# A change to a kernel

A Trainium2 kernel in raw Bass. Each change is traced through the code before it is run; then its result is given, and at the end why.

## The inputs

From the reference program:

~~~python
kernel_name = 'mk_cond_resid_d2_seqx_r4_6b83bc'
~~~

The reference program's inputs, by name, type and shape:

~~~text
x: float32 [16, 256, 256]
cond_8: float32 [16, 8]
L0_cond_W_up: float32 [8, 512, 256]
L0_cond_b_up: float32 [8, 512]
L0_cond_W_gate: float32 [8, 512, 256]
L0_cond_b_gate: float32 [8, 512]
L0_cond_W_down: float32 [8, 256, 512]
L0_cond_b_down: float32 [8, 256]
L1_cond_skill_gate: float32 [8, 256, 1024]
L1_cond_skill_up: float32 [8, 256, 1024]
L1_cond_skill_down: float32 [8, 1024, 256]
L1_cond_shared_gate: float32 [256, 1024]
L1_cond_shared_up: float32 [256, 1024]
L1_cond_shared_down: float32 [1024, 256]
~~~

## The kernel

This version passes the check below.

~~~python
from contextlib import ExitStack
import concourse.bass as bass
from concourse import mybir
P = 128
ALU = mybir.AluOpType
ACT = mybir.ActivationFunctionType
F32 = mybir.dt.float32
F32R = mybir.dt.float32r
I32 = mybir.dt.int32
U32 = mybir.dt.uint32
NUM_MOE_LAYERS = 12
MIX = 1.0 / NUM_MOE_LAYERS
PLAN = [("S", 0), ("S", 1), ("A", 0), ("A", 1), ("S", 2), ("A", 2), ("A", 3),
        ("L", 0), ("L", 1), ("B", 0), ("B", 1), ("S", 3), ("B", 2), ("B", 3)]
LAST_PLAN = [step for step in PLAN if step[0] != "L"]
NPOS = len(PLAN)
LAG = 2
GATE, UP, DOWN = range(3)
PIECES = 12
SPLIT_AT = {0: [2], 1: [3], 2: [4], 3: [5], 5: [6], 6: [7], 7: [8], 8: [9], 9: [10], 10: [11], 11: [12]}
LAST_SPLIT_AT = {0: [2], 1: [3], 2: [4], 3: [5], 4: [6], 5: [7], 6: [8], 7: [9], 8: [10], 9: [11]}
AHEAD = 1
SHARED_PIECES = 6
BLK = 32
X_BATCH, UP_BATCH, GATE_BATCH, DOWN_BATCH = 0, 1, 3, 5
BATCHES = 7
BATCH_AT = {0: 0, 1: 1, 2: 2, 3: 3, 4: 4, 6: 5, 7: 6}
def kernel_body(
    nc: bass.Bass,
    x: bass.AP,
    cond: bass.AP,
    up0_w: bass.AP,
    up0_b: bass.AP,
    gate0_w: bass.AP,
    gate0_b: bass.AP,
    down0_w: bass.AP,
    down0_b: bass.AP,
    skill_gate: bass.AP,
    skill_up: bass.AP,
    skill_down: bass.AP,
    shared_gate: bass.AP,
    shared_up: bass.AP,
    shared_down: bass.AP,
    out: bass.AP,
):
    B, S, D = x.shape
    E, H = up0_b.shape
    I = shared_gate.shape[1]
    SC, DC, HC = S // P, D // P, H // P
    HALF = I // 2
    IC = HALF // P
    assert (SC, DC, HC, IC) == (2, 2, 4, 4) and cond.shape == (B, E) and E == 8
    Q = P // BLK
    DQ, HQ = D // Q, H // Q
    def position(b, j):
        return 2 + NPOS * b + j
    def piece(b, m):
        return PIECES * b + m
    def batch(s, i):
        return BATCHES * s + i
    ctx = ExitStack()
    with ctx:
        def sb(name, shape, dt=F32):
            return ctx.enter_context(nc.sbuf_tensor(name, shape, dt))
        def bank(name, shape):
            return ctx.enter_context(nc.psum_tensor(name, shape, F32))
        def sem(name):
            return ctx.enter_context(nc.semaphore(name))
        ident = sb("ident", [P, P])
        ones = sb("ones", [B, P])
        logits = sb("logits", [B, E])
        top = sb("top", [B, 8])
        top_at = sb("top_at", [B, 8], U32)
        neg_max = sb("neg_max", [B, 1])
        exps = sb("exps", [B, 8])
        exp_sum = sb("exp_sum", [B, 1])
        exp_inv = sb("exp_inv", [B, 1])
        probs = sb("probs", [B, 2])
        pair_sum = sb("pair_sum", [B, 1])
        pair_inv = sb("pair_inv", [B, 1])
        pair_w = sb("pair_w", [B, 2])
        pair_w2 = sb("pair_w2", [B, 2])
        choice = sb("choice", [B, 2])
        choice_diag = sb("choice_diag", [B, B, 2])
        weight = sb("weight", [B, 2])
        weight_diag = sb("weight_diag", [B, B, 2])
        route = sb("route", [P, B, 2])
        expert = sb("expert", [P, B, 2], I32)
        bias_rows = sb("bias_rows", [E * HC, 2, P])
        bias_down_rows = sb("bias_down_rows", [E, D])
        bias_up = sb("bias_up", [P, E * HC])
        bias_gate = sb("bias_gate", [P, E * HC])
        bias_down = sb("bias_down", [P, E * DC])
        x_raw = sb("x_raw", [P, S // BLK, DQ])
        up0_raw = sb("up0_raw", [P, H // BLK, DQ])
        gate0_raw = sb("gate0_raw", [P, H // BLK, DQ])
        down0_raw = sb("down0_raw", [P, D // BLK, HQ])
        turned = [sb(f"turned{r}", [P, H]) for r in range(2)]
        xT = sb("xT", [P, DC, S])
        xT_hi, xT_lo = sb("xT_hi", [P, DC, S], F32R), sb("xT_lo", [P, DC, S], F32R)
        up0_hi, up0_lo = sb("up0_hi", [P, DC, H], F32R), sb("up0_lo", [P, DC, H], F32R)
        gate0_hi, gate0_lo = sb("gate0_hi", [P, DC, H], F32R), sb("gate0_lo", [P, DC, H], F32R)
        down0_hi, down0_lo = sb("down0_hi", [P, HC, D], F32R), sb("down0_lo", [P, HC, D], F32R)
        x1T = sb("x1T", [P, DC, S])
        x1_hi, x1_lo = sb("x1_hi", [P, DC, S], F32R), sb("x1_lo", [P, DC, S], F32R)
        raw = [[sb(f"raw{r}_{k}", [P, DC * HALF]) for k in ("gate", "up", "down")] for r in range(2)]
        w_hi = [[sb(f"w_hi{r}_{k}", [P, DC * HALF], F32R) for k in ("gate", "up", "down")] for r in range(4)]
        w_lo = [[sb(f"w_lo{r}_{k}", [P, DC * HALF], F32R) for k in ("gate", "up", "down")] for r in range(4)]
        act_out = sb("act_out", [P, 2, 2, S])
        hidden = sb("hidden", [P, 2, 2, S])
        h_hi = [sb(f"h_hi{r}", [P, 2, S], F32R) for r in range(2)]
        h_lo = [sb(f"h_lo{r}", [P, 2, S], F32R) for r in range(2)]
        y = sb("y", [P, SC, D])
        gate_ps = [bank(f"gate_ps{r}", [P, 2, S]) for r in range(2)]
        up_ps = [bank(f"up_ps{r}", [P, 2, S]) for r in range(2)]
        sum0_ps = [bank(f"sum0_ps{r}", [P, 512]) for r in range(2)]
        out_ps = [bank(f"out_ps{r}", [P, 512]) for r in range(2)]
        s_ident0 = sem("ident_zeroed")
        s_ident = sem("ident_ready")
        s_cond = sem("cond_loaded")
        s_bias = sem("bias_loaded")
        s_chain = sem("vector_chain")
        s_top = sem("top_ready")
        s_exp = sem("exps_ready")
        s_top_at = sem("top_at_ready")
        s_diag = sem("choice_diag_ready")
        s_spread = sem("choices_spread")
        s_wdiag = sem("weight_diag_ready")
        s_wspread = sem("weights_spread")
        s_expert = sem("experts_ready")
        s_biasT = sem("bias_transposed")
        s_x = sem("x_loaded")
        s_w0 = [sem(f"layer0_{k}_loaded") for k in ("gate", "up", "down")]
        s_raw = [[sem(f"raw{r}_{k}_loaded") for k in ("gate", "up", "down")] for r in range(2)]
        s_tr = sem("batch_transposed")
        s_tr_hi = sem("batch_hi_ready")
        s_tr_lo = sem("batch_lo_ready")
        s_shared_hi = sem("shared_piece_hi_ready")
        s_shared_lo = sem("shared_piece_lo_ready")
        s_w_hi = sem("piece_hi_ready")
        s_w_lo = sem("piece_lo_ready")
        s_up0 = sem("first_layer0_up_done")
        s_gu = sem("gate_up_done")
        s_act = sem("act_done")
        s_mul = sem("hidden_done")
        s_h_hi = sem("hidden_hi_ready")
        s_h_lo = sem("hidden_lo_ready")
        s_down = sem("down_done")
        s_act_c0 = sem("last_act_chunk0_done")
        s_mul_c0 = sem("last_hidden_chunk0_done")
        s_h_hi_c0 = sem("last_hidden_chunk0_hi_ready")
        s_h_lo_c0 = sem("last_hidden_chunk0_lo_ready")
        s_x1T = sem("x1T_ready")
        s_x1_hi = sem("x1_hi_ready")
        s_x1_lo = sem("x1_lo_ready")
        s_free = [sem(f"out_bank{r}_read") for r in range(2)]
        s_out = sem("out_stored")
        def half_of(kind, k):
            return k // 2 + (2 if kind == "S" else 0)
        def chunk(r, kind, dc, ic):
            c = dc * HALF + ic * P
            return w_hi[r][kind][:, c:c + P], w_lo[r][kind][:, c:c + P]
        def raw_order(t, kind):
            return t[:, :].rearrange("p (k a c) -> p k c a", c=DC, a=P) if kind == DOWN else t[:, :]
        def split_view(t, kind):
            return t[:, :].rearrange("p (k c a) -> p k c a", c=DC, a=P) if kind == DOWN else t[:, :]
        def sum_cols(sc):
            return out_ps[sc][:, 0:D].rearrange("p (c a) -> p c a", c=DC)
        def y_cols(sc):
            return y[:, sc, :].rearrange("p (a c) -> p c a", c=DC)
        def batch_views(i):
            flat = "p a b -> p (a b)"
            if i == X_BATCH:
                return tuple(t[:, :, :].rearrange(flat) for t in (xT, xT_hi, xT_lo))
            t = turned[i % 2]
            if i < GATE_BATCH:
                return t[:, :], up0_hi[:, i - UP_BATCH, :], up0_lo[:, i - UP_BATCH, :]
            if i < DOWN_BATCH:
                return t[:, :], gate0_hi[:, i - GATE_BATCH, :], gate0_lo[:, i - GATE_BATCH, :]
            k = 2 * (i - DOWN_BATCH)
            return (t[:, :].rearrange("p (k a c) -> p k c a", c=DC, a=P),
                    down0_hi[:, k:k + 2, :].rearrange("p k (c a) -> p k c a", c=DC),
                    down0_lo[:, k:k + 2, :].rearrange("p k (c a) -> p k c a", c=DC))
        def loop(eng, count):
            return nc.Fori(0, count, engines=(eng.engine,), hint_back_edge=True)
        block = ctx.enter_context(nc.Block())
        @block.sync
        def _(sp):
            out_rows = out.rearrange("b (c p) d -> b p c d", c=SC)
            x_blocks = x.rearrange("b (n r) (q k) -> b q r n k", r=BLK, q=Q)
            layer0_blocks = [gate0_w.rearrange("e (n r) (q k) -> e q r n k", r=BLK, q=Q),
                             up0_w.rearrange("e (n r) (q k) -> e q r n k", r=BLK, q=Q),
                             down0_w.rearrange("e (n r) (q k) -> e q r n k", r=BLK, q=Q)]
            layer0_raw = [gate0_raw, up0_raw, down0_raw]
            skill_rows = [skill_gate.rearrange("e (p c) i -> e p c i", p=P),
                          skill_up.rearrange("e (p c) i -> e p c i", p=P),
                          skill_down.rearrange("e (c p) d -> e p c d", p=P)]
            shared_rows = [shared_gate.rearrange("(p c) i -> p c i", p=P),
                           shared_up.rearrange("(p c) i -> p c i", p=P),
                           shared_down.rearrange("(c p) d -> p c d", p=P)]
            def raw_view(r, kind):
                return raw[r][kind][:, :].rearrange("p (c n) -> p c n", c=(IC if kind == DOWN else DC))
            def load_blocks(raw, blocks, at, loaded):
                for q in range(Q):
                    sp.dma_start(raw[q * BLK:(q + 1) * BLK, :, :],
                                 blocks[bass.ds(at, 1), q].rearrange("o r n k -> (o r) n k")).then_inc(loaded, 16)
            def load_x(s):
                load_blocks(x_raw, x_blocks, s, s_x)
            def load_layer0(kind, e):
                load_blocks(layer0_raw[kind], layer0_blocks[kind], e, s_w0[kind])
            def load_piece(m, e):
                h, kind = m // 3, m % 3
                k = h % 2
                rows = skill_rows[kind][bass.ds(e, 1)].rearrange("o p c n -> (o p) c n")
                part = rows[:, k * IC:(k + 1) * IC, :] if kind == DOWN else rows[:, :, k * HALF:(k + 1) * HALF]
                sp.dma_start(raw_view(h % 2, kind), part).then_inc(s_raw[h % 2][kind], 16)
            def pick(s, choice_no):
                return sp.value_load(expert[0:1, bass.ds(s, 1), choice_no:choice_no + 1].rearrange("p a b -> p (a b)"),
                                     min_val=0, max_val=E - 1)
            sp.dma_start(logits[:, :], cond[:, :]).then_inc(s_cond, 16)
            load_x(0)
            sp.dma_start(raw_view(0, GATE), shared_rows[GATE][:, :, 0:HALF]).then_inc(s_raw[0][GATE], 16)
            sp.wait_ge(s_top_at, 1)
            e_a = sp.value_load(top_at[0:1, 0:1], min_val=0, max_val=E - 1)
            for kind in (UP, GATE, DOWN):
                load_layer0(kind, e_a)
            sp.dma_start(raw_view(0, UP), shared_rows[UP][:, :, 0:HALF]).then_inc(s_raw[0][UP], 16)
            sp.dma_start(raw_view(0, DOWN), shared_rows[DOWN][:, 0:IC, :]).then_inc(s_raw[0][DOWN], 16)
            for kind in (GATE, UP):
                sp.dma_start(raw_view(1, kind), shared_rows[kind][:, :, HALF:I]).then_inc(s_raw[1][kind], 16)
            sp.dma_start(raw_view(1, DOWN), shared_rows[DOWN][:, IC:2 * IC, :]).then_inc(s_raw[1][DOWN], 16)
            sp.wait_ge(s_expert, 1)
            e_next = pick(1, 0)
            sp.wait_ge(s_tr, batch(0, X_BATCH) + 1)
            load_x(1)
            sp.wait_ge(s_shared_lo, 1)
            load_piece(0, e_a)
            for kind, last in ((UP, UP_BATCH + 1), (GATE, GATE_BATCH + 1)):
                sp.wait_ge(s_tr, batch(0, last) + 1)
                load_layer0(kind, e_next)
            for m in (1, 2):
                sp.wait_ge(s_shared_lo, m + 1)
                load_piece(m, e_a)
            sp.wait_ge(s_tr, batch(0, DOWN_BATCH + 1) + 1)
            load_layer0(DOWN, e_next)
            for m in range(3, 6):
                sp.wait_ge(s_shared_lo, m + 1)
                load_piece(m, e_a)
            e_b = pick(0, 1)
            for m in (6, 7):
                sp.wait_ge(s_w_lo, piece(0, m - 6) + 1)
                load_piece(m, e_b)
            def store(b):
                sp.wait_ge(s_free[0], b + 2)
                sp.wait_ge(s_free[1], b + 2)
                sp.dma_start(out_rows[bass.ds(b, 1)].rearrange("o p c d -> (o p) c d"), y[:, :, :]).then_inc(s_out, 16)
            def rest_of_b(b):
                e = pick(b, 1)
                for m in range(8, PIECES):
                    sp.wait_ge(s_w_lo, piece(b, m - 6) + 1)
                    load_piece(m, e)
            def sample(b, layer0):
                rest_of_b(b)
                if layer0:
                    e0 = pick(b + 2, 0)
                    sp.wait_ge(s_tr, batch(b + 1, X_BATCH) + 1)
                    load_x(b + 2)
                    sp.wait_ge(s_tr, batch(b + 1, UP_BATCH + 1) + 1)
                    load_layer0(UP, e0)
                    sp.wait_ge(s_tr, batch(b + 1, GATE_BATCH + 1) + 1)
                    load_layer0(GATE, e0)
                    sp.wait_ge(s_tr, batch(b + 1, DOWN_BATCH + 1) + 1)
                    load_layer0(DOWN, e0)
                e_first = pick(b + 1, 0)
                for m in range(6):
                    sp.wait_ge(s_w_lo, piece(b, m + 6) + 1)
                    load_piece(m, e_first)
                e_second = pick(b + 1, 1)
                sp.wait_ge(s_w_lo, piece(b + 1, 0) + 1)
                load_piece(6, e_second)
                store(b)
                sp.wait_ge(s_w_lo, piece(b + 1, AHEAD) + 1)
                load_piece(7, e_second)
            with loop(sp, B - 2) as b:
                sample(b, True)
            sample(B - 2, False)
            rest_of_b(B - 1)
            store(B - 1)
            sp.wait_ge(s_out, 16 * (B + 1))
        @block.gpsimd
        def _(pool):
            pool.sem_inc(s_out, 16)
            nc.gpsimd.memset(ident[:, :], 0.0).then_inc(s_ident0, 1)
            nc.gpsimd.memset(ones[:, :], 1.0).then_inc(s_ident, 1)
            pool.wait_ge(s_ident0, 1)
            nc.gpsimd.affine_select(out=ident[:, :], in_=ident[:, :], compare_op=ALU.not_equal, fill=1.0,
                                    base=0, pattern=[[-1, P]], channel_multiplier=1).then_inc(s_ident, 1)
            for k, bias in enumerate((up0_b, gate0_b)):
                for q in range(Q):
                    pool.dma_start(bias_rows[:, k, q * BLK:(q + 1) * BLK],
                                   bias.rearrange("e (q c r) -> q e c r", q=Q, c=HC)[q]).then_inc(s_bias, 16)
            pool.dma_start(bias_down_rows[:, :], down0_b[:, :]).then_inc(s_bias, 16)
            for m in range(SHARED_PIECES):
                half, kind = m // 3, m % 3
                pool.wait_ge(s_shared_hi, m + 1)
                nc.gpsimd.tensor_tensor(split_view(w_lo[2 + half][kind], kind), raw_order(raw[half][kind], kind),
                                        split_view(w_hi[2 + half][kind], kind).bitcast(F32),
                                        ALU.subtract).then_inc(s_shared_lo, 1)
        @block.scalar
        def _(act):
            def split_hi(m, place, nth, done):
                h, kind = m // 3 % 2, m % 3
                act.wait_ge(s_raw[h][kind], 16 * nth)
                nc.scalar.activation(split_view(w_hi[place][kind], kind), raw_order(raw[h][kind], kind),
                                     ACT.Copy).then_inc(done, 1)
            def split_hi_shared(m):
                split_hi(m, 2 + m // 3, 1, s_shared_hi)
            def split_hi_routed(b, m):
                if m >= PIECES:
                    b, m = b + 1, m - PIECES
                split_hi(m, m // 3 % 2, 2 * b + m // 6 + 2, s_w_hi)
            def transposed_hi(s, i):
                act.wait_ge(s_tr, batch(s, i) + 1)
                turned_cols, hi, _ = batch_views(i)
                nc.scalar.activation(hi, turned_cols, ACT.Copy).then_inc(s_tr_hi, 1)
            def activate(n, r, kind, k, e, first=False):
                if first:
                    act.wait_ge(s_up0, n + 1)
                else:
                    act.wait_ge(s_gu, n + 1)
                if kind == "L":
                    for c in range(2):
                        ins = nc.scalar.activation(act_out[:, r, c, :], up_ps[r][:, c, :], ACT.Silu,
                                                   bias=bias_up[:, bass.ds(e * HC + 2 * k + c, 1)])
                    ins.then_inc(s_act, 1)
                else:
                    nc.scalar.activation(act_out[:, r, :, :].rearrange("p a b -> p (a b)"),
                                         gate_ps[r][:, :, :].rearrange("p a b -> p (a b)"),
                                         ACT.Gelu_apprx_tanh).then_inc(s_act, 1)
            def hidden_hi(n, r, used=True):
                act.wait_ge(s_mul, n + 1)
                if used:
                    act.wait_ge(s_down, n - 1)
                nc.scalar.activation(h_hi[r][:, :, :].rearrange("p a b -> p (a b)"),
                                     hidden[:, r, :, :].rearrange("p a b -> p (a b)"), ACT.Copy).then_inc(s_h_hi, 1)
            def last_activate(n, r):
                act.wait_ge(s_gu, n + 1)
                for c, done in enumerate((s_act_c0, s_act)):
                    nc.scalar.activation(act_out[:, r, c, :], gate_ps[r][:, c, :],
                                         ACT.Gelu_apprx_tanh).then_inc(done, 1)
            def last_hidden_hi(n, r, b):
                act.wait_ge(s_down, n - 1)
                act.wait_ge(s_mul_c0, b + 1)
                nc.scalar.activation(h_hi[r][:, 0, :], hidden[:, r, 0, :], ACT.Copy).then_inc(s_h_hi_c0, 1)
                act.wait_ge(s_mul, n + 1)
                nc.scalar.activation(h_hi[r][:, 1, :], hidden[:, r, 1, :], ACT.Copy).then_inc(s_h_hi, 1)
            def next_x1_hi(s):
                act.wait_ge(s_x1T, s + 1)
                nc.scalar.activation(x1_hi[:, :, :].rearrange("p a b -> p (a b)"),
                                     x1T[:, :, :].rearrange("p a b -> p (a b)"), ACT.Copy).then_inc(s_x1_hi, 1)
            def evacuate(b, n_last):
                act.wait_ge(s_down, n_last + 1)
                act.wait_ge(s_out, 16 * (b + 1))
                nc.scalar.activation(y_cols(0), sum_cols(0), ACT.Copy).then_inc(s_free[0], 1)
            def pick(s):
                return act.value_load(expert[0:1, bass.ds(s, 1), 0:1].rearrange("p a b -> p (a b)"),
                                      min_val=0, max_val=E - 1)
            act.wait_ge(s_top, 1)
            nc.scalar.activation(exps[:, :], top[:, :], ACT.Exp, bias=neg_max[:, 0:1],
                                 accum_out=exp_sum[:, 0:1]).then_inc(s_exp, 1)
            nc.scalar.preload_act_table(ACT.Silu)
            transposed_hi(0, X_BATCH)
            split_hi_shared(0)
            act.wait_ge(s_expert, 1)
            e0 = pick(0)
            for i in range(UP_BATCH, GATE_BATCH + 1):
                transposed_hi(0, i)
            act.wait_ge(s_free[1], 1)
            activate(0, 0, "L", 0, e0, first=True)
            transposed_hi(0, GATE_BATCH + 1)
            activate(1, 1, "L", 1, e0, first=True)
            for i in range(DOWN_BATCH, BATCHES):
                transposed_hi(0, i)
            split_hi_shared(1)
            for k in range(2):
                hidden_hi(k, k, used=False)
            split_hi_shared(2)
            nc.scalar.preload_act_table(ACT.Gelu_apprx_tanh)
            next_x1_hi(0)
            for m in range(3, SHARED_PIECES):
                split_hi_shared(m)
            split_hi_routed(0, 0)
            with loop(act, B - 1) as b:
                e0 = pick(b + 1)
                split_hi_routed(b, AHEAD)
                for j, (kind, k) in enumerate(PLAN[:-1]):
                    n = position(b, j)
                    activate(n, j % 2, kind, k, e0)
                    hidden_hi(n, j % 2)
                    if j in BATCH_AT:
                        transposed_hi(b + 1, BATCH_AT[j])
                    for m in SPLIT_AT.get(j, ()):
                        split_hi_routed(b, m)
                n, r = position(b, NPOS - 1), (NPOS - 1) % 2
                last_activate(n, r)
                next_x1_hi(b + 1)
                last_hidden_hi(n, r, b)
                evacuate(b, n)
            b = B - 1
            split_hi_routed(b, AHEAD)
            for j, (kind, k) in enumerate(LAST_PLAN[:-1]):
                n = position(b, j)
                activate(n, j % 2, kind, k, None)
                hidden_hi(n, j % 2)
                for m in LAST_SPLIT_AT.get(j, ()):
                    split_hi_routed(b, m)
            n, r = position(b, len(LAST_PLAN) - 1), (len(LAST_PLAN) - 1) % 2
            last_activate(n, r)
            last_hidden_hi(n, r, b)
            evacuate(b, n)
        @block.vector
        def _(dve):
            def split_lo_routed(b, m):
                if m >= PIECES:
                    b, m = b + 1, m - PIECES
                h, kind = m // 3 % 2, m % 3
                dve.wait_ge(s_w_hi, piece(b, m) + 1)
                nc.vector.tensor_tensor(split_view(w_lo[h][kind], kind), raw_order(raw[h][kind], kind),
                                        split_view(w_hi[h][kind], kind).bitcast(F32),
                                        ALU.subtract).then_inc(s_w_lo, 1)
            def transpose_batch(s, i):
                if i >= 3:
                    dve.wait_ge(s_tr_lo, batch(s, i - 2) + 1)
                if i == X_BATCH:
                    dve.wait_ge(s_x, 16 * Q * (s + 1))
                    dst = xT[:, :, :].rearrange("p c (n r) -> p c n r", r=BLK)
                    src = x_raw[:, :, :].rearrange("p n (a c) -> p c n a", c=DC)
                elif i < DOWN_BATCH:
                    kind, dc = (UP, i - UP_BATCH) if i < GATE_BATCH else (GATE, i - GATE_BATCH)
                    dve.wait_ge(s_w0[kind], 16 * Q * (s + 1))
                    raw0 = up0_raw if kind == UP else gate0_raw
                    dst = turned[i % 2][:, :].rearrange("p (c q r) -> p q c r", c=HC, q=Q)
                    src = raw0[:, :, :].rearrange("p (q c) (a k) -> p k q c a", q=Q, k=DC)[:, dc]
                else:
                    dve.wait_ge(s_w0[DOWN], 16 * Q * (s + 1))
                    k = 2 * (i - DOWN_BATCH)
                    dst = turned[i % 2][:, :].rearrange("p (c n r) -> p c n r", c=2, r=BLK)
                    src = down0_raw[:, :, k * BLK:(k + 2) * BLK].rearrange("p n (c a) -> p c n a", c=2)
                nc.vector.transpose(dst, src).then_inc(s_tr, 1)
            def transposed_lo(s, i):
                dve.wait_ge(s_tr_hi, batch(s, i) + 1)
                turned_cols, hi, lo = batch_views(i)
                nc.vector.tensor_tensor(lo, turned_cols, hi.bitcast(F32), ALU.subtract).then_inc(s_tr_lo, 1)
            def multiply(n, r, kind, k, b, e, first=False):
                dve.wait_ge(s_act, n + 1)
                if first:
                    dve.wait_ge(s_gu, n + 1)
                flat = "p a b -> p (a b)"
                if kind == "L":
                    for c in range(2):
                        ins = nc.vector.scalar_tensor_tensor(
                            out=hidden[:, r, c, :], in0=gate_ps[r][:, c, :],
                            scalar=bias_gate[:, bass.ds(e * HC + 2 * k + c, 1)], in1=act_out[:, r, c, :],
                            op0=ALU.add, op1=ALU.mult)
                    ins.then_inc(s_mul, 1)
                elif kind == "S":
                    nc.vector.tensor_tensor(hidden[:, r, :, :].rearrange(flat), up_ps[r][:, :, :].rearrange(flat),
                                            act_out[:, r, :, :].rearrange(flat), ALU.mult).then_inc(s_mul, 1)
                else:
                    nc.vector.scalar_tensor_tensor(
                        out=hidden[:, r, :, :].rearrange(flat), in0=act_out[:, r, :, :].rearrange(flat),
                        scalar=route[:, bass.ds(b, 1), "AB".index(kind):"AB".index(kind) + 1].rearrange(flat),
                        in1=up_ps[r][:, :, :].rearrange(flat), op0=ALU.mult, op1=ALU.mult).then_inc(s_mul, 1)
            def hidden_lo(n, r):
                dve.wait_ge(s_h_hi, n + 1)
                flat = "p a b -> p (a b)"
                nc.vector.tensor_tensor(h_lo[r][:, :, :].rearrange(flat), hidden[:, r, :, :].rearrange(flat),
                                        h_hi[r][:, :, :].rearrange(flat).bitcast(F32), ALU.subtract).then_inc(s_h_lo, 1)
            def last_multiply(n, r, b):
                for c, (ready, value, done) in enumerate(((s_act_c0, b + 1, s_mul_c0), (s_act, n + 1, s_mul))):
                    dve.wait_ge(ready, value)
                    nc.vector.scalar_tensor_tensor(
                        out=hidden[:, r, c, :], in0=act_out[:, r, c, :],
                        scalar=route[:, bass.ds(b, 1), 1:2].rearrange("p a b -> p (a b)"),
                        in1=up_ps[r][:, c, :], op0=ALU.mult, op1=ALU.mult).then_inc(done, 1)
            def last_hidden_lo(n, r, b):
                for c, (ready, value, done) in enumerate(((s_h_hi_c0, b + 1, s_h_lo_c0), (s_h_hi, n + 1, s_h_lo))):
                    dve.wait_ge(ready, value)
                    nc.vector.tensor_tensor(h_lo[r][:, c, :], hidden[:, r, c, :], h_hi[r][:, c, :].bitcast(F32),
                                            ALU.subtract).then_inc(done, 1)
            def next_x1T(s, n, e):
                dve.wait_ge(s_down, n + 1)
                for dc in range(DC):
                    ins = nc.vector.scalar_tensor_tensor(
                        out=x1T[:, dc, :], in0=sum0_ps[dc][:, 0:S],
                        scalar=bias_down[:, bass.ds(e + dc * E, 1)],
                        in1=xT[:, dc, :], op0=ALU.add, op1=ALU.add)
                ins.then_inc(s_x1T, 1)
            def next_x1_lo(s):
                dve.wait_ge(s_x1_hi, s + 1)
                flat = "p a b -> p (a b)"
                nc.vector.tensor_tensor(x1_lo[:, :, :].rearrange(flat), x1T[:, :, :].rearrange(flat),
                                        x1_hi[:, :, :].rearrange(flat).bitcast(F32), ALU.subtract).then_inc(s_x1_lo, 1)
            def evacuate(b, n_last):
                dve.wait_ge(s_down, n_last + 1)
                dve.wait_ge(s_out, 16 * (b + 1))
                nc.vector.tensor_copy(y_cols(1), sum_cols(1)).then_inc(s_free[1], 1)
            def pick(s):
                return dve.value_load(expert[0:1, bass.ds(s, 1), 0:1].rearrange("p a b -> p (a b)"),
                                      min_val=0, max_val=E - 1)
            links = [0]
            def chained(ins):
                links[0] += 1
                ins.then_inc(s_chain, 1)
                dve.wait_ge(s_chain, links[0])
            dve.wait_ge(s_cond, 16)
            chained(nc.vector.max(top[:, :], logits[:, :]))
            nc.vector.tensor_scalar(neg_max[:, :], top[:, 0:1], -1.0, None, ALU.mult).then_inc(s_top, 1)
            nc.vector.max_index(top_at[:, :], top[:, :], logits[:, :]).then_inc(s_top_at, 1)
            dve.wait_ge(s_top_at, 1)
            chained(nc.vector.tensor_copy(choice[:, :], top_at[:, 0:2]))
            def diagonal(dst, src):
                return nc.vector.tensor_tensor(dst[:, :, :],
                                               src[:, :].rearrange("p (o c) -> p o c", o=1).to_broadcast([B, B, 2]),
                                               ident[0:B, 0:B].rearrange("p (b o) -> p b o", o=1).to_broadcast([B, B, 2]),
                                               ALU.mult)
            dve.wait_ge(s_ident, 2)
            diagonal(choice_diag, choice).then_inc(s_diag, 1)
            dve.wait_ge(s_exp, 1)
            chained(nc.vector.reciprocal(exp_inv[:, :], exp_sum[:, :]))
            dve.wait_ge(s_spread, 1)
            nc.vector.tensor_copy(expert[:, :, :].rearrange("p b c -> p (b c)"), sum0_ps[1][:, 0:2 * B]).then_inc(s_expert, 1)
            chained(nc.vector.tensor_scalar(probs[:, :], exps[:, 0:2], exp_inv[:, 0:1], None, ALU.mult))
            chained(nc.vector.tensor_tensor(pair_sum[:, :], probs[:, 0:1], probs[:, 1:2], ALU.add))
            chained(nc.vector.reciprocal(pair_inv[:, :], pair_sum[:, :]))
            chained(nc.vector.tensor_scalar(pair_w[:, :], probs[:, :], pair_inv[:, 0:1], None, ALU.mult))
            chained(nc.vector.tensor_scalar(pair_w2[:, :], pair_w[:, :], 1.0 - MIX, None, ALU.mult))
            chained(nc.vector.scalar_tensor_tensor(out=weight[:, :], in0=pair_w[:, :], scalar=MIX, in1=pair_w2[:, :],
                                                   op0=ALU.mult, op1=ALU.add))
            diagonal(weight_diag, weight).then_inc(s_wdiag, 1)
            transpose_batch(0, X_BATCH)
            transposed_lo(0, X_BATCH)
            dve.wait_ge(s_wspread, 1)
            nc.vector.tensor_copy(route[:, :, :].rearrange("p b c -> p (b c)"), out_ps[0][:, 0:2 * B]).then_inc(s_free[0], 1)
            dve.wait_ge(s_expert, 1)
            e0 = pick(0)
            for first in (UP_BATCH, GATE_BATCH):
                for i in range(first, first + 2):
                    transpose_batch(0, i)
                for i in range(first, first + 2):
                    transposed_lo(0, i)
                if first == UP_BATCH:
                    dve.wait_ge(s_biasT, 1)
                    nc.vector.tensor_copy(bias_up[:, :], out_ps[1][:, 0:E * HC])
                    nc.vector.tensor_copy(bias_gate[:, :], out_ps[1][:, P:P + E * HC])
                    nc.vector.tensor_copy(bias_down[:, :], out_ps[1][:, 2 * P:2 * P + E * DC]).then_inc(s_free[1], 1)
            for i in range(DOWN_BATCH, BATCHES):
                transpose_batch(0, i)
            dve.wait_ge(s_free[1], 1)
            for k in range(2):
                multiply(k, k, "L", k, None, e0, first=True)
                transposed_lo(0, DOWN_BATCH + k)
            for k in range(2):
                hidden_lo(k, k)
            next_x1T(0, 1, e0)
            next_x1_lo(0)
            dve.wait_ge(s_free[0], 1)
            split_lo_routed(0, 0)
            x1_at = PLAN.index(("L", 1)) + LAG + 1
            with loop(dve, B - 1) as b:
                e0 = pick(b + 1)
                split_lo_routed(b, AHEAD)
                for j, (kind, k) in enumerate(PLAN[:-1]):
                    n = position(b, j)
                    if j == x1_at:
                        next_x1T(b + 1, position(b, j - LAG - 1), e0)
                    multiply(n, j % 2, kind, k, b, e0)
                    if j in BATCH_AT:
                        transpose_batch(b + 1, BATCH_AT[j])
                    for m in SPLIT_AT.get(j - 1, ()):
                        split_lo_routed(b, m)
                    hidden_lo(n, j % 2)
                    if j in BATCH_AT:
                        transposed_lo(b + 1, BATCH_AT[j])
                n, r = position(b, NPOS - 1), (NPOS - 1) % 2
                last_multiply(n, r, b)
                last_hidden_lo(n, r, b)
                next_x1_lo(b + 1)
                evacuate(b, n)
            b = B - 1
            split_lo_routed(b, AHEAD)
            for j, (kind, k) in enumerate(LAST_PLAN[:-1]):
                n = position(b, j)
                multiply(n, j % 2, kind, k, b, None)
                for m in LAST_SPLIT_AT.get(j - 1, ()):
                    split_lo_routed(b, m)
                hidden_lo(n, j % 2)
            n, r = position(b, len(LAST_PLAN) - 1), (len(LAST_PLAN) - 1) % 2
            last_multiply(n, r, b)
            last_hidden_lo(n, r, b)
            evacuate(b, n)
        @block.tensor
        def _(pe):
            def three_passes(ps, w, m, first, last):
                nc.tensor.matmul(ps, w[0], m[0], start=first, stop=False)
                nc.tensor.matmul(ps, w[0], m[1], start=False, stop=False)
                return nc.tensor.matmul(ps, w[1], m[0], start=False, stop=last)
            def gate_up(n, r, kind, k):
                pe.wait_ge(s_mul, n - 1)
                for c in range(2):
                    for ps, what in ((gate_ps, GATE), (up_ps, UP)):
                        for dc in range(DC):
                            if kind == "L":
                                col = slice((2 * k + c) * P, (2 * k + c + 1) * P)
                                hi, lo = (gate0_hi, gate0_lo) if what == GATE else (up0_hi, up0_lo)
                                w = hi[:, dc, col], lo[:, dc, col]
                                m = xT_hi[:, dc, :], xT_lo[:, dc, :]
                            else:
                                w = chunk(half_of(kind, k), what, dc, 2 * (k % 2) + c)
                                m = x1_hi[:, dc, :], x1_lo[:, dc, :]
                            ins = three_passes(ps[r][:, c, :], w, m, dc == 0, dc == DC - 1)
                ins.then_inc(s_gu, 1)
            def down(n, r, kind, k, first, last, b=None):
                if not last:
                    pe.wait_ge(s_h_lo, n + 1)
                if kind == "L":
                    for c in range(2):
                        hc = 2 * k + c
                        for dc in range(DC):
                            col = slice(dc * P, (dc + 1) * P)
                            ins = three_passes(sum0_ps[dc][:, 0:S],
                                               (down0_hi[:, hc, col], down0_lo[:, hc, col]),
                                               (h_hi[r][:, c, :], h_lo[r][:, c, :]),
                                               hc == 0, hc == HC - 1)
                else:
                    if first:
                        for sc in range(SC):
                            for dc in range(DC):
                                nc.tensor.matmul(out_ps[sc][:, dc * P:(dc + 1) * P], x1T[:, dc, sc * P:(sc + 1) * P],
                                                 ident[:, :], is_transpose=True, start=(dc == 0), stop=False,
                                                 skip_group_check=True)
                    place = half_of(kind, k)
                    for c in range(2):
                        if last:
                            pe.wait_ge(*((s_h_lo_c0, b + 1) if c == 0 else (s_h_lo, n + 1)))
                        at = (2 * (k % 2) + c) * D
                        w = w_hi[place][DOWN][:, at:at + D], w_lo[place][DOWN][:, at:at + D]
                        for sc in range(SC):
                            col = slice(sc * P, (sc + 1) * P)
                            h = h_hi[r][:, c, col], h_lo[r][:, c, col]
                            ps = out_ps[sc][:, 0:D]
                            for a, (i1, i2) in enumerate(((0, 0), (0, 1), (1, 0))):
                                ins = nc.tensor.matmul(ps, h[i1], w[i2], start=False,
                                                       stop=(last and c == 1 and a == 2), skip_group_check=True)
                ins.then_inc(s_down, 1)
            pe.wait_ge(s_ident, 2)
            pe.wait_ge(s_diag, 1)
            nc.tensor.matmul(sum0_ps[1][:, 0:2 * B], ones[:, :], choice_diag[:, :, :].rearrange("p a b -> p (a b)"),
                             start=True, stop=True).then_inc(s_spread, 1)
            pe.wait_ge(s_wdiag, 1)
            nc.tensor.matmul(out_ps[0][:, 0:2 * B], ones[:, :], weight_diag[:, :, :].rearrange("p a b -> p (a b)"),
                             start=True, stop=True).then_inc(s_wspread, 1)
            pe.wait_ge(s_bias, 16 * (2 * Q + 1))
            for c in range(2):
                nc.tensor.transpose(out_ps[1][:, c * P:c * P + E * HC], bias_rows[:, c, :], ident[0:E * HC, 0:E * HC])
            for dc in range(DC):
                at = 2 * P + dc * E
                ins = nc.tensor.transpose(out_ps[1][:, at:at + E],
                                          bias_down_rows[:, :].rearrange("e (p c) -> e c p", c=DC)[:, dc, :],
                                          ident[0:E, 0:E])
            ins.then_inc(s_biasT, 1)
            for ps, hi, lo, first, done in ((up_ps, up0_hi, up0_lo, UP_BATCH, s_up0),
                                            (gate_ps, gate0_hi, gate0_lo, GATE_BATCH, s_gu)):
                for dc in range(DC):
                    pe.wait_ge(s_tr_lo, batch(0, first + dc) + 1)
                    for r in range(2):
                        for c in range(2):
                            col = slice((2 * r + c) * P, (2 * r + c + 1) * P)
                            for a, (w, m) in enumerate(((hi, xT_hi), (hi, xT_lo), (lo, xT_hi))):
                                ins = nc.tensor.matmul(ps[r][:, c, :], w[:, dc, col], m[:, dc, :],
                                                       start=(dc == 0 and c == 0 and a == 0),
                                                       stop=(dc == DC - 1 and a == 2), skip_group_check=True)
                        if dc == DC - 1:
                            ins.then_inc(done, 1)
            pe.wait_ge(s_expert, 1)
            for k in range(2):
                pe.wait_ge(s_tr_lo, batch(0, DOWN_BATCH + k) + 1)
                down(k, k, "L", k, False, False)
            pe.wait_ge(s_shared_lo, 2)
            def sample(b, plan, layer0):
                steps = len(plan)
                pe.wait_ge(s_x1_lo, b + 1)
                for j in range(steps + LAG):
                    if j < steps:
                        kind, k = plan[j]
                        if kind in "AB" and k % 2 == 0:
                            pe.wait_ge(s_w_lo, piece(b, 6 * (kind == "B") + 3 * (k // 2) + UP) + 1)
                        if (kind, k) == ("S", 2):
                            pe.wait_ge(s_shared_lo, 5)
                        if kind == "L" and k == 0:
                            pe.wait_ge(s_tr_lo, batch(b + 1, GATE_BATCH + 1) + 1)
                        gate_up(position(b, j), j % 2, kind, k)
                    if j >= LAG:
                        kind, k = plan[j - LAG]
                        if kind in "AB" and k % 2 == 0:
                            pe.wait_ge(s_w_lo, piece(b, 6 * (kind == "B") + 3 * (k // 2) + DOWN) + 1)
                        if kind == "S" and k % 2 == 0:
                            pe.wait_ge(s_shared_lo, 3 * (k // 2) + DOWN + 1)
                        if kind == "L" and k == 0:
                            pe.wait_ge(s_tr_lo, batch(b + 1, DOWN_BATCH + 1) + 1)
                            pe.wait_ge(s_x1T, b + 1)
                        if j == LAG:
                            pe.wait_ge(s_free[0], b + 1)
                            pe.wait_ge(s_free[1], b + 1)
                        down(position(b, j - LAG), j % 2, kind, k, j == LAG, j == steps + LAG - 1, b)
            with loop(pe, B - 1) as b:
                sample(b, PLAN, True)
            sample(B - 1, LAST_PLAN, False)
_INS = ['x', 'cond_8', 'L0_cond_W_up', 'L0_cond_b_up', 'L0_cond_W_gate', 'L0_cond_b_gate', 'L0_cond_W_down',
        'L0_cond_b_down', 'L1_cond_skill_gate', 'L1_cond_skill_up', 'L1_cond_skill_down', 'L1_cond_shared_gate',
        'L1_cond_shared_up', 'L1_cond_shared_down']
def kernel(**inputs):
    import numpy as _np
    import concourse.bacc as _bacc
    from concourse import mybir as _mybir
    from concourse.bass_utils import run_bass_kernel_spmd as _run
    nc = _bacc.Bacc("TRN2", target_bir_lowering=False, num_devices=1)
    arrays, args = {}, []
    for name in _INS:
        a = _np.ascontiguousarray(inputs[name])
        arrays[f"in_{name}_dram"] = a
        args.append(nc.dram_tensor(f"in_{name}_dram", a.shape, _mybir.dt.from_np(a.dtype), kind="ExternalInput").ap())
    shape = arrays["in_x_dram"].shape
    args.append(nc.dram_tensor("out_dram", shape, _mybir.dt.float32, kind="ExternalOutput").ap())
    kernel_body(nc, *args)
    r = _run(nc, [arrays], core_ids=[0])
    return r.results[0]["out_dram"]
~~~

## The check

Each version is built for the chip and then run in the instruction-level simulator with its race detector on. The run must end, and the outputs must be finite and agree with the reference within bounds. A version can fail by a data race, a semaphore race, a deadlock, NaN or inf, wrong values, a read of memory that it has not written, or a refusal by the build. The simulator fills memory that was never written with NaN and refuses most reads of bytes that still belong to an earlier tile. The race detector takes semaphore waits and drains, with what follows from them, as order. Queue order serves between TensorE's matmuls and transposes, except in the row-tile case below; on another engine it does not order a compute instruction's write after an earlier compute instruction's read, whatever the distance. It also counts as data races, when nothing orders them, two engines on one PSUM bank and 32-partition quadrant, reads included; two matmuls from different row tiles of one tiling mode into one bank and quadrant; and two Pool instructions in which different Q7 cores both read or both write the same 16 partitions, the cores being counted from each operand's start partition. A wait on an engine's compute instruction covers its earlier compute instructions. Most reads of SBUF or PSUM bytes last written under another tensor's name are refused, padding included.

## Change 1, to the kernel above

~~~diff
--- before.py
+++ after.py
@@ -21,6 +21,7 @@
 LAST_SPLIT_AT = {0: [2], 1: [3], 2: [4], 3: [5], 4: [6], 5: [7], 6: [8], 7: [9], 8: [10], 9: [11]}
 AHEAD = 1
 SHARED_PIECES = 6
+WARM_LOADS, WARM_HIDDEN, WARM_X1 = 16, 8, 10
 BLK = 32
 X_BATCH, UP_BATCH, GATE_BATCH, DOWN_BATCH = 0, 1, 3, 5
 BATCHES = 7
@@ -373,17 +374,16 @@
             split_hi_shared(0)
             act.wait_ge(s_expert, 1)
             e0 = pick(0)
-            for i in range(UP_BATCH, GATE_BATCH + 1):
+            for i in range(UP_BATCH, DOWN_BATCH):
                 transposed_hi(0, i)
             act.wait_ge(s_free[1], 1)
-            activate(0, 0, "L", 0, e0, first=True)
-            transposed_hi(0, GATE_BATCH + 1)
-            activate(1, 1, "L", 1, e0, first=True)
+            for k in range(2):
+                activate(k, k, "L", k, e0, first=True)
             for i in range(DOWN_BATCH, BATCHES):
                 transposed_hi(0, i)
+            hidden_hi(0, 0, used=False)
             split_hi_shared(1)
-            for k in range(2):
-                hidden_hi(k, k, used=False)
+            hidden_hi(1, 1, used=False)
             split_hi_shared(2)
             nc.scalar.preload_act_table(ACT.Gelu_apprx_tanh)
             next_x1_hi(0)
@@ -544,23 +544,24 @@
             nc.vector.tensor_copy(route[:, :, :].rearrange("p b c -> p (b c)"), out_ps[0][:, 0:2 * B]).then_inc(s_free[0], 1)
             dve.wait_ge(s_expert, 1)
             e0 = pick(0)
-            for first in (UP_BATCH, GATE_BATCH):
-                for i in range(first, first + 2):
-                    transpose_batch(0, i)
-                for i in range(first, first + 2):
-                    transposed_lo(0, i)
-                if first == UP_BATCH:
-                    dve.wait_ge(s_biasT, 1)
-                    nc.vector.tensor_copy(bias_up[:, :], out_ps[1][:, 0:E * HC])
-                    nc.vector.tensor_copy(bias_gate[:, :], out_ps[1][:, P:P + E * HC])
-                    nc.vector.tensor_copy(bias_down[:, :], out_ps[1][:, 2 * P:2 * P + E * DC]).then_inc(s_free[1], 1)
-            for i in range(DOWN_BATCH, BATCHES):
+            for i in (UP_BATCH, UP_BATCH + 1):
+                transpose_batch(0, i)
+            for i in (UP_BATCH, UP_BATCH + 1):
+                transposed_lo(0, i)
+            for i in (GATE_BATCH, GATE_BATCH + 1):
+                transpose_batch(0, i)
+            dve.wait_ge(s_biasT, 1)
+            nc.vector.tensor_copy(bias_up[:, :], out_ps[1][:, 0:E * HC])
+            nc.vector.tensor_copy(bias_gate[:, :], out_ps[1][:, P:P + E * HC])
+            nc.vector.tensor_copy(bias_down[:, :], out_ps[1][:, 2 * P:2 * P + E * DC]).then_inc(s_free[1], 1)
+            for i in (GATE_BATCH, GATE_BATCH + 1):
+                transposed_lo(0, i)
+            for i in (DOWN_BATCH, DOWN_BATCH + 1):
                 transpose_batch(0, i)
             dve.wait_ge(s_free[1], 1)
             for k in range(2):
                 multiply(k, k, "L", k, None, e0, first=True)
                 transposed_lo(0, DOWN_BATCH + k)
-            for k in range(2):
                 hidden_lo(k, k)
             next_x1T(0, 1, e0)
             next_x1_lo(0)
@@ -653,6 +654,16 @@
                                 ins = nc.tensor.matmul(ps, h[i1], w[i2], start=False,
                                                        stop=(last and c == 1 and a == 2), skip_group_check=True)
                 ins.then_inc(s_down, 1)
+            def biases_to_columns():
+                pe.wait_ge(s_bias, 16 * (2 * Q + 1))
+                for c in range(2):
+                    nc.tensor.transpose(out_ps[1][:, c * P:c * P + E * HC], bias_rows[:, c, :], ident[0:E * HC, 0:E * HC])
+                for dc in range(DC):
+                    at = 2 * P + dc * E
+                    ins = nc.tensor.transpose(out_ps[1][:, at:at + E],
+                                              bias_down_rows[:, :].rearrange("e (p c) -> e c p", c=DC)[:, dc, :],
+                                              ident[0:E, 0:E])
+                ins.then_inc(s_biasT, 1)
             pe.wait_ge(s_ident, 2)
             pe.wait_ge(s_diag, 1)
             nc.tensor.matmul(sum0_ps[1][:, 0:2 * B], ones[:, :], choice_diag[:, :, :].rearrange("p a b -> p (a b)"),
@@ -660,15 +671,10 @@
             pe.wait_ge(s_wdiag, 1)
             nc.tensor.matmul(out_ps[0][:, 0:2 * B], ones[:, :], weight_diag[:, :, :].rearrange("p a b -> p (a b)"),
                              start=True, stop=True).then_inc(s_wspread, 1)
-            pe.wait_ge(s_bias, 16 * (2 * Q + 1))
-            for c in range(2):
-                nc.tensor.transpose(out_ps[1][:, c * P:c * P + E * HC], bias_rows[:, c, :], ident[0:E * HC, 0:E * HC])
-            for dc in range(DC):
-                at = 2 * P + dc * E
-                ins = nc.tensor.transpose(out_ps[1][:, at:at + E],
-                                          bias_down_rows[:, :].rearrange("e (p c) -> e c p", c=DC)[:, dc, :],
-                                          ident[0:E, 0:E])
-            ins.then_inc(s_biasT, 1)
+            def keep_warm(ps, count):
+                for _ in range(count):
+                    nc.tensor.matmul(ps[:, 0:P], ident[:, :], ident[:, :], start=True, stop=True)
+            keep_warm(sum0_ps[0], WARM_LOADS)
             for ps, hi, lo, first, done in ((up_ps, up0_hi, up0_lo, UP_BATCH, s_up0),
                                             (gate_ps, gate0_hi, gate0_lo, GATE_BATCH, s_gu)):
                 for dc in range(DC):
@@ -682,10 +688,15 @@
                                                        stop=(dc == DC - 1 and a == 2), skip_group_check=True)
                         if dc == DC - 1:
                             ins.then_inc(done, 1)
+                if ps is up_ps:
+                    biases_to_columns()
+            keep_warm(sum0_ps[0], WARM_HIDDEN)
             pe.wait_ge(s_expert, 1)
             for k in range(2):
                 pe.wait_ge(s_tr_lo, batch(0, DOWN_BATCH + k) + 1)
                 down(k, k, "L", k, False, False)
+            pe.wait_ge(s_free[0], 1)
+            keep_warm(out_ps[0], WARM_X1)
             pe.wait_ge(s_shared_lo, 2)
             def sample(b, plan, layer0):
                 steps = len(plan)
~~~

### Trace

1. The diff, hunk by hunk.
- Constants `WARM_LOADS, WARM_HIDDEN, WARM_X1 = 16, 8, 10`.
- Scalar prologue: `transposed_hi` for batches 1..4 now all precede `act.wait_ge(s_free[1], 1)` and both `activate` calls. `hidden_hi(0)` moves before `split_hi_shared(1)`. Touches s_tr, s_tr_hi, s_up0, s_act, s_mul, s_h_hi, s_shared_hi.
- Vector prologue: the bias copies out of `out_ps[1]` (wait s_biasT, increment s_free[1]) move between transposes 3,4 and `transposed_lo` 3,4. `hidden_lo(k, k)` joins the multiply loop.
- Tensor: the bias transposes become `biases_to_columns`, keeping the s_bias wait and the s_biasT increment.
- Tensor: `keep_warm` is added, with 16 matmuls into `sum0_ps[0][:, 0:128]`.
- Tensor: `biases_to_columns()` runs after the up matmuls. Then 8 warm matmuls go into `sum0_ps[0]`, and after a new `pe.wait_ge(s_free[0], 1)` 10 go into `out_ps[0]`.

2. New queue orders, with s_tr = s_tr_hi = s_tr_lo = i+1 after batch i of sample 0.
- ACT: hi0, shared0, wait expert, hi1..hi4, wait s_free[1]≥1, act0 (s_up0≥1), act1 (s_up0≥2), hi5, hi6, hh0 (s_mul≥1), shared1, hh1 (s_mul≥2), shared2, x1_hi.
- DVE: T0, lo0, route copy, T1, T2, lo1, lo2, T3 (s_tr_lo≥2), T4 (≥3), wait s_biasT, copies, lo3, lo4, T5 (≥4), T6 (≥5), mul0, lo5, hlo0, mul1, lo6, hlo1, x1T.
- PE: spread, wspread, warm16, up (s_tr_lo≥2, ≥3), biases, gate (≥4, ≥5), warm8, down0 (s_tr_lo≥6, s_h_lo≥1), down1 (≥7, s_h_lo≥2), wait s_free[0], warm10.

3. Does the later s_biasT close a cycle? DVE waits on s_biasT before lo3. PE raises it after up, which needs only s_tr_lo≥3, given by lo2 earlier on DVE, and s_bias = 16·9 = 144 from Pool's nine DMAs, issued before Pool's first s_shared_hi wait. ACT's hi4 needs s_tr≥5. T4 stands before the DVE's s_biasT wait, so hi4 is reachable. lo3 and lo4 need s_tr_hi≥4 and ≥5, and hi3, hi4 now precede ACT's s_free[1] wait. That wait is met by the third bias copy. No cycle forms here.

4. Does the merged loop close a cycle? mul0 needs s_act≥1 and s_gu≥1; gate needs lo4, already issued. lo5 needs hi5, which follows act1; act1 needs s_up0≥2 only. hlo0 needs s_h_hi≥1 from hh0, which follows hi6; hi6 needs s_tr≥7 from T6, issued before mul0. hh0 needs s_mul≥1 from mul0. mul1 needs s_act≥2, s_gu≥2. hlo1 needs hh1, behind shared1, which waits `s_raw[0][UP]`≥16; sync issues that DMA after s_top_at alone. Every wait has its increment upstream.

5. Semaphore counts. Each counter keeps one incrementing engine for these steps and the same order: s_tr_hi 1..7, s_tr_lo 1..7, s_mul 1,2, s_h_hi 1,2, s_h_lo 1,2, s_shared_hi 1..6. The warm matmuls increment nothing. The new `pe.wait_ge(s_free[0], 1)`: the first increment is the route copy. The second is ACT's `evacuate(0)`, which needs s_down≥16 from PE's later sample. So only one increment can meet the wait.

6. `turned` reuse. T3 writes `turned[1]` after s_tr_lo≥2: lo1 is done, and lo1 waited s_tr_hi≥2, so hi1's read is covered. T4 writes `turned[0]` after s_tr_lo≥3. T5 and T6 wait ≥4 and ≥5, and lo3, lo4 stand before them. These waits are inside `transpose_batch` and travel with each call.

7. `out_ps[1]`. PE writes it, DVE waits s_biasT≥1 and reads it. Readers of the bias tiles: ACT waits s_free[1]≥1 before act0, DVE waits `s_free[1], 1` before mul0; a wait on the third copy covers the first two. The next PE write to `out_ps[1]` is in sample 0 at j == LAG after `s_free[1]`≥1. Concurrent banks differ: ACT reads `up_ps`, PE writes `gate_ps`.

8. Operands of `keep_warm`. `ident` is fp32 [128,128] in SBUF for both operands, output [128,128] fp32, 512 bytes of one bank. Pool wrote `ident` under that name, and PE waited `s_ident`≥2 before spread. A plain fp32 matmul into PSUM; `ident·ident` is finite. Each is a complete group with start and stop. All use the full array, so no row-tile pair shares a bank: earlier, `sum0_ps[0]` has no writer.

9. warm16 and warm8 into `sum0_ps[0]`. Does another engine touch that bank meanwhile? DVE's expert copy reads `sum0_ps[1]`, a separate bank. The first non-PE access to `sum0_ps[0]` is `next_x1T(0, 1, e0)` after `dve.wait_ge(s_down, 2)`, which covers every earlier PE instruction. Values: down0 at hc = 0 issues `start=True` on `sum0_ps[dc][:, 0:256]`. The Trainium skill, "PSUM — Partial Sum Buffer", states that such a first matmul clears the written-bits of the bank and overwrites, and that matmuls start and complete in program order. Warm8 stands before down0, so no group is open when it runs, and its identity data is overwritten.

10. warm10 into `out_ps[0][:, 0:128]`. Earlier accesses: the wspread matmul writes columns 0:2B, and DVE's route copy reads them and increments s_free[0]. The new wait orders warm10 after that read. Is there a row-tile clash with wspread, whose contraction is B partitions? The copy waited s_wspread≥1, so wspread finished before the copy, which finished before warm10; the order runs through semaphores. During warm10 DVE reads `sum0_ps`, other banks. The next reader of `out_ps[0]` is ACT's `evacuate(0)` after s_down≥16.

11. Values in `out_ps[0]` for sample 0. At `first`, sc = 0, dc = 0 issues the fp32 transpose with `start=True` on columns 0:128: bits cleared over the bank, identity data overwritten. dc = 1 with `start=False` finds columns 128:256 clear and overwrites. The later matmuls accumulate onto both. Warm data does not survive. Samples 1..B−1 see no warm matmul, as `keep_warm` is outside the loop.

12. New PE neighbours. The bias transposes (32 and 8 rows) now sit between up and gate matmuls. They write `out_ps[1]`, while neighbours write `up_ps` and `gate_ps`, so different banks. Their `first_mm` clearing reaches only `out_ps[1]`, and the up groups are closed by then.

13. Reordered hidden steps. hh0 reads `hidden[:, 0]` after s_mul≥1; hlo0 reads `hidden[:, 0]` and `h_hi[0]` after s_h_hi≥1, which follows mul0's completion. mul1 writes `hidden[:, 1]`, disjoint from slot 0. down0 waits s_h_lo≥1, down1 ≥2. In the loop, position 2 reuses slot 0 after `gate_up` waits s_mul≥1 and PE waits s_x1_lo≥1, which follows s_down≥2. `hidden_hi(2)` waits s_down≥1 before rewriting `h_hi[0]`.

14. Weighing. No cycle, no changed count, no unordered access and no surviving warm data were found. The riskiest new access is warm10 into `out_ps[0]` against DVE's route copy, closed by `pe.wait_ge(s_free[0], 1)`; next is warm8 before the `sum0_ps[0]` group, closed by `start` at hc == 0. The forecast is a pass.

Verdict before the run: it passes the check (chance of passing: 88 in 100).

### Result

The version passed the check.

## Why change 1 passed

A near version failed with a data race:

~~~text
PsumBankConflict: PSUM bank conflict (core 0): DVE READ(out_ps0) and the earlier PE WRITE(out_ps0) both use PSUM bank 6, partitions 0-31, and nothing orders them: the earlier instruction is PE instruction #12 and engine DVE is only synchronized with PE instructions through #2.
Prior Instruction I-1483 :  PE Matmult out=[dt.float32@out_ps0_set+384:[[512, 128], [1, 128]]] in=[dt.float32@ident_set:[[128, 128], [1, 128]], dt.float32@ident_set:[[128, 128], [1, 128]]] start_tensor_calc=True stop_tensor_calc=True tile_size=(128, 128) tile_position=(0, 0) 
[cut]
~~~

From that version to this one:

~~~diff
--- before.py
+++ after.py
@@ -672,8 +672,8 @@
             nc.tensor.matmul(out_ps[0][:, 0:2 * B], ones[:, :], weight_diag[:, :, :].rearrange("p a b -> p (a b)"),
                              start=True, stop=True).then_inc(s_wspread, 1)
-            def keep_warm(count):
+            def keep_warm(ps, count):
                 for _ in range(count):
-                    nc.tensor.matmul(out_ps[0][:, 3 * P:4 * P], ident[:, :], ident[:, :], start=True, stop=True)
-            keep_warm(WARM_LOADS)
+                    nc.tensor.matmul(ps[:, 0:P], ident[:, :], ident[:, :], start=True, stop=True)
+            keep_warm(sum0_ps[0], WARM_LOADS)
             for ps, hi, lo, first, done in ((up_ps, up0_hi, up0_lo, UP_BATCH, s_up0),
                                             (gate_ps, gate0_hi, gate0_lo, GATE_BATCH, s_gu)):
@@ -691,10 +691,11 @@
                 if ps is up_ps:
                     biases_to_columns()
-            keep_warm(WARM_HIDDEN)
+            keep_warm(sum0_ps[0], WARM_HIDDEN)
             pe.wait_ge(s_expert, 1)
             for k in range(2):
                 pe.wait_ge(s_tr_lo, batch(0, DOWN_BATCH + k) + 1)
                 down(k, k, "L", k, False, False)
-            keep_warm(WARM_X1)
+            pe.wait_ge(s_free[0], 1)
+            keep_warm(out_ps[0], WARM_X1)
             pe.wait_ge(s_shared_lo, 2)
             def sample(b, plan, layer0):
~~~

The riskiest new lines are the `keep_warm` matmuls: filler writes into PSUM banks that other engines read. The rule stands in the check, in the message and in the Trainium skill, "PSUM — Partial Sum Buffer": two engines on one bank and quadrant collide even at disjoint columns, so they need order.

The near version wrote all three warm runs to `out_ps[0][:, 3 * P:4 * P]`. The first run, of 16, had no wait that covered VectorE's read of that bank; the two later runs stood behind `s_tr_lo` waits that did. The message shows such a matmul, I-1483, at offset 384 of `out_ps0`, PE instruction #12, one of those 16, while DVE was synchronized only through #2. The DVE instruction is cut; the only DVE read of that bank in the code is the route copy from `out_ps[0][:, 0:2 * B]`, which waits only on `s_wspread`. The columns were disjoint, the bank the same. Before the change no PE write to `out_ps[0]` stood between the `s_wspread` matmul and the loop's `s_free[0]` wait.

This version sends the 16 and the 8 matmuls to `sum0_ps[0]`, which no other engine touches until `next_x1T` has waited `s_down` ≥ 2. The 10 matmuls into `out_ps[0]` follow `pe.wait_ge(s_free[0], 1)`, raised by the route copy; that wait repeats an order TensorE already has, since it waited `s_tr_lo` ≥ 2, raised by a VectorE instruction after the copy. Moving the 16 out of `out_ps[0]` is what removes the reported conflict. The later `start` matmuls, at `hc == 0` and `dc == 0`, overwrite the identity data. On a chip: not run.

The trace in hindsight. Step 9 decided it: it found no other engine on `sum0_ps[0]` before `s_down` ≥ 2, and step 10 closed the `out_ps[0]` writes against the route copy with `pe.wait_ge(s_free[0], 1)`. The near run failed in that bank, but on the run of 16 that step 9 covers. Steps 10 and 14 credit the new wait without seeing that the earlier `s_tr_lo` waits already order the 10 matmuls after the route copy, so step 14 ranked the wrong access as the riskiest. The pass settles, for the simulator, that plain fp32 `ident` operands build and that the start-flagged matmuls leave no warm data in the output.

To carry over. When filler matmuls are added to keep TensorE busy, check for each target PSUM bank every ScalarE or VectorE access that can overlap them, unused columns being no protection. Each that shares a 32-partition quadrant with the filler needs an order between it and the filler, such as a semaphore, or the filler needs a bank or quadrant that is idle then.
